# A change to a kernel

A Trainium2 kernel in raw Bass. Each change is traced through the code before it is run; then its result is given, and at the end why.

## The inputs

The reference program's inputs, by name, type and shape:

~~~text
x: float32 [4, 512, 512]
ctx_2048: float32 [4, 64, 512]
mask_BxS2_ik0: int32 [4, 64]
mask_BxS2_bf1: bool [4, 64]
L0_xattn_ln1_scale: float32 [512]
L0_xattn_ln1_offset: float32 [512]
L0_xattn_wq1: float32 [512, 2048]
L0_xattn_bq1: float32 [2048]
L0_xattn_wk1: float32 [512, 2048]
L0_xattn_bk1: float32 [2048]
L0_xattn_wv1: float32 [512, 2048]
L0_xattn_bv1: float32 [2048]
L0_xattn_wo1: float32 [2048, 512]
L0_xattn_bo1: float32 [512]
L0_xattn_bias_k1: float32 [1, 1, 16, 128]
L0_xattn_bias_v1: float32 [1, 1, 16, 128]
L0_xattn_ln2_scale: float32 [512]
L0_xattn_ln2_offset: float32 [512]
L0_xattn_wq2: float32 [512, 2048]
L0_xattn_bq2: float32 [2048]
L0_xattn_wk2: float32 [512, 2048]
L0_xattn_bk2: float32 [2048]
L0_xattn_wv2: float32 [512, 2048]
L0_xattn_bv2: float32 [2048]
L0_xattn_wo2: float32 [2048, 512]
L0_xattn_bo2: float32 [512]
L0_xattn_bias_k2: float32 [1, 1, 16, 128]
L0_xattn_bias_v2: float32 [1, 1, 16, 128]
L0_xattn_ln_mlp_scale: float32 [512]
L0_xattn_ln_mlp_offset: float32 [512]
L0_xattn_w_fc1: float32 [512, 2048]
L0_xattn_b_fc1: float32 [2048]
L0_xattn_w_fc2: float32 [2048, 512]
L0_xattn_b_fc2: float32 [512]
L1_xattn_w_q: float32 [512, 512]
L1_xattn_w_k: float32 [512, 512]
L1_xattn_w_v: float32 [512, 512]
L1_xattn_w_o: float32 [512, 512]
L1_xattn_alpha: float32 []
L2_xattn_q_w: float32 [512, 512]
L2_xattn_q_b: float32 [512]
L2_xattn_kv_w: float32 [512, 1024]
L2_xattn_kv_b: float32 [1024]
L2_xattn_out_w: float32 [512, 512]
L2_xattn_out_b: float32 [512]
L2_xattn_postnorm_w: float32 [512]
L2_xattn_mlp_w1: float32 [512, 2048]
L2_xattn_mlp_b1: float32 [2048]
L2_xattn_mlp_w2: float32 [2048, 512]
L2_xattn_mlp_b2: float32 [512]
L3_xattn_ln1_w: float32 [512]
L3_xattn_ln1_b: float32 [512]
L3_xattn_q_w: float32 [512, 512]
L3_xattn_q_b: float32 [512]
L3_xattn_k_w: float32 [512, 512]
L3_xattn_k_b: float32 [512]
L3_xattn_v_w: float32 [512, 512]
L3_xattn_v_b: float32 [512]
L3_xattn_cproj_w: float32 [512, 512]
L3_xattn_cproj_b: float32 [512]
L3_xattn_ln2_w: float32 [512]
L3_xattn_ln2_b: float32 [512]
L3_xattn_fc_w: float32 [512, 2048]
L3_xattn_fc_b: float32 [2048]
L3_xattn_proj_w: float32 [2048, 512]
L3_xattn_proj_b: float32 [512]
~~~

## The kernel

This version passes the check below. Parts that the changes do not touch are left out, as marked.

~~~python
from contextlib import ExitStack
import concourse.bass as bass
from concourse import mybir
F32 = mybir.dt.float32
F32R = mybir.dt.float32r
I32 = mybir.dt.int32
U8 = mybir.dt.uint8
ALU = mybir.AluOpType
ACT = mybir.ActivationFunctionType
AX = mybir.AxisListType
P = 128
B = 4
S = 512
# ... lines 14 to 22 left out
H = 16
HK0 = 128
HG = 4
HD = D // H
BLOCKS = {}
def _count_blocks():
    at = 0
# ... lines 30 to 62 left out
    def sbuf(self, name, shape, dt, ctx=None):
        return (ctx or self.ctx).enter_context(self.nc.sbuf_tensor(name, shape, dt))
# ... lines 65 to 74 left out
        at = COLUMNS[name] + j
# ... lines 76 to 117 left out
def normalise_stage(n, tag, src, scale, offset, kind, eps, parts=None, plain=None, first_block=None, src_dram=None, preload=()):
    nc = n.nc
    RING = 2 * KT
    with ExitStack() as mem:
# ... lines 122 to 127 left out
        scaled = n.sbuf(f"{tag}_scaled", [P, RING if parts else 1, D], F32, mem)
# ... lines 129 to 132 left out
        rows_ready, tile_turned = n.sem(f"{tag}_rows_ready"), n.sem(f"{tag}_turned_ready")
# ... lines 134 to 159 left out
        def _(dve):
# ... lines 161 to 166 left out
            def rows_of(c):
# ... lines 168 to 170 left out
                if kind == "none":
# ... lines 172 to 175 left out
                    last.then_inc(rows_ready, 1)
# ... lines 177 to 181 left out
                if kind == "rms":
                    link(dve.tensor_tensor(second[:, half, :], mean_var[:, half, :, 0], mean_var[:, half, :, 0], ALU.mult))
                    link(dve.tensor_tensor(second[:, half, :], second[:, half, :], mean_var[:, half, :, 1], ALU.add))
                    dve.tensor_scalar(second[:, half, :], second[:, half, :], eps, None, ALU.add).then_inc(variance_ready, 1)
                else:
                    dve.tensor_scalar(second[:, half, :], mean_var[:, half, :, 1], eps, None, ALU.add).then_inc(variance_ready, 1)
            def scale_rows(c):
# ... lines 189 to 200 left out
                last.then_inc(rows_ready, 1)
            def split(c):
                hi, lo = parts
                for k in range(KT):
# ... lines 205 to 207 left out
                    dve.tensor_tensor(lo[:, k, here], scaled[:, i % RING, :], hi[:, k, here].bitcast(F32),
# ... lines 209 to 222 left out
        def _(pe):
            for c in range(B):
                pe.wait_ge(rows_ready, c + 1)
# ... lines 226 to 233 left out
        def _(act):
# ... lines 235 to 237 left out
            def turned_out(c):
                for k in range(KT):
# ... lines 240 to 242 left out
                    outs = [plain[:, k, here]] if plain is not None else [parts[0][:, k, here], scaled[:, i % RING, :]]
                    if parts and i >= RING:
                        act.wait_ge(split_done, i - RING + 1)
# ... lines 246 to 255 left out
def add_bias(n, pool, row, added):
    for t in range(TILES):
        pool.tensor_tensor(n.x[:, t, :], n.x[:, t, :], row[:, :], ALU.add).then_inc(added, 1)
def l0_attention_stage(n, tag, norm, blocks, bias_row):
    nc = n.nc
    K1 = C + 1
    W = HG * K1
# ... lines 263 to 265 left out
    with ExitStack() as mem:
# ... lines 267 to 280 left out
        total = n.sbuf(f"{tag}_total", [P, 2, TPB * HG], F32, mem)
# ... lines 282 to 295 left out
        s = {k: n.sem(f"{tag}_{k}") for k in (
            "wk_loaded", "wv_loaded", "wq_loaded", "wo_loaded", "biases_loaded", "learnt_zeroed", "bias_added",
            "prep_done", "prep_out", "logits_done", "logits_read", "shifted", "exped", "chain",
            "probs_ready", "turned_done", "turned_out", "turned_hi", "map_hi", "map_split", "out_done", "out_added", "learnt_stored", "learnt_p_stored", "learnt_loaded",
# ... lines 300 to 329 left out
        def _(pe):
            pe.sem_inc(s["turned_done"], 4)
            pe.sem_inc(s["out_done"], 8)
# ... lines 333 to 380 left out
            def turn(g, b):
                pe.wait_ge(s["probs_ready"], g * B + b + 1)
                for pair in range(HG // 2):
                    pe.wait_ge(s["turned_out"], 2 * (g * B + b) + pair + 1)
                    for j in range(TPB):
                        last = pe.transpose(turned[:, pair, j * P:(j + 1) * P],
                                            probs[:, b % 2, j, 2 * pair:2 * pair + 2, :].rearrange("p h c -> p (h c)"),
                                            n.ident[:, :])
                    last.then_inc(s["turned_done"], 1)
            def out_tile(g, b, j):
# ... lines 391 to 394 left out
                pe.wait_ge(s["out_added"], TPB * (g * B + b) + j + 1)
                tokens = slice(j * P, (j + 1) * P)
                for pair in range(HG // 2):
                    last = product3(pe, added[:, j % 2, :],
                                    (probs_hi[:, b % 2, pair, tokens], probs_lo[:, b % 2, pair, tokens]),
                                    (map_hi[:, pair, b, :], map_lo[:, pair, b, :]), pair == 0, pair == HG // 2 - 1)
                last.then_inc(s["out_done"], 1)
# ... lines 402 to 427 left out
            for t in range(TILES):
                if t % TPB == 0:
                    pe.wait_ge(s["turned_out"], 2 * groups + t // TPB + 3)
                pe.wait_ge(s["out_added"], TPB * groups + t + 1)
                pe.matmul(added[:, t % 2, :], learnt_T[:, t, :], learnt_map[:, :], start=True, stop=True)\
                    .then_inc(s["out_done"], 1)
        @block.scalar
        def _(act):
# ... lines 436 to 481 left out
            def turned_copies(g, b):
                act.wait_ge(s["out_done"], TPB * (g * B + b) + 4)
                for pair in range(HG // 2):
                    act.wait_ge(s["turned_done"], 2 * (g * B + b) + pair + 5)
                    act.copy(probs_hi[:, b % 2, pair, :], turned[:, pair, :]).then_inc(s["turned_hi"], 1)
# ... lines 487 to 498 left out
            for first in (0, LOW, AGAIN):
                act.dma_start(learnt_raw[first:first + H, :], scratch).then_inc(s["learnt_loaded"], 16)
            act.wait_ge(s["out_done"], TPB * (H // HG) * B + 8)
# ... lines 502 to 506 left out
        def _(dve):
            dve.sem_inc(s["logits_read"], 1)
            dve.sem_inc(s["out_added"], 2)
            dve.sem_inc(s["learnt_p_stored"], 16)
            LINKS = 3
            def shift(g, b, between=lambda step: None):
                dve.wait_ge(s["logits_done"], g * B + b + 1)
                flat = soft[:, b % 2, :, :, :].rearrange("p t h c -> p t (h c)")
                add = query_bias[:, b, :, :].rearrange("p h c -> p (h c)").unsqueeze(1).to_broadcast([P, TPB, W])
                dve.tensor_tensor(flat, wide[:, :, 0:W], add, ALU.add).then_inc(s["logits_read"], 1)
# ... lines 517 to 524 left out
            def normalise(g, b):
                rows = soft[:, b % 2, :, :, :].rearrange("p t h c -> p (t h) c")
                dve.wait_ge(s["exped"], g * B + b + 1)
                dve.tensor_reduce(total[:, b % 2, :], rows, AX.X, ALU.add).then_inc(s["chain"], 1)
                dve.wait_ge(s["chain"], LINKS * (g * B + b) + 2)
                dve.reciprocal(inverse[:, b % 2, :], total[:, b % 2, :]).then_inc(s["chain"], 1)
# ... lines 531 to 539 left out
            def split_map(g):
                for pair in range(HG // 2):
                    dve.wait_ge(s["prep_out"], g * PREP + MAPS + (pair + 1) * CTOK // C)
                    whole = whole_map[pair]
                    dve.tensor_copy(map_hi[:, pair, :, :], whole).then_inc(s["map_hi"], 1)
                    dve.wait_ge(s["map_hi"], g * (HG // 2) + pair + 1)
                    dve.tensor_tensor(map_lo[:, pair, :, :], whole, map_hi[:, pair, :, :].bitcast(F32), ALU.subtract)\
                        .then_inc(s["map_split"], 1)
            def split_probs(g, b):
                for pair in range(HG // 2):
                    dve.wait_ge(s["turned_hi"], 2 * (g * B + b) + pair + 1)
                    dve.tensor_tensor(probs_lo[:, b % 2, pair, :], turned[:, pair, :], probs_hi[:, b % 2, pair, :].bitcast(F32),
                                      ALU.subtract).then_inc(s["turned_out"], 1)
            def add_out(at, t):
                dve.wait_ge(s["bias_added"], t + 1)
                dve.wait_ge(s["out_done"], at + 9)
                dve.tensor_tensor(n.x[:, t, :], added[:, t % 2, :], n.x[:, t, :], ALU.add).then_inc(s["out_added"], 1)
            def add_outs(g, b, first, end):
                for j in range(first, end):
# ... lines 559 to 594 left out
def l1_attention_stage(n, tag, turned_x, weights, preload):
    nc = n.nc
    SCALE = float(D) ** -0.5
    with ExitStack() as mem:
# ... lines 599 to 605 left out
        top, total, inverse = (n.sbuf(f"{tag}_{w}", [P, 2, TPB], F32, mem) for w in ("top", "total", "inverse"))
# ... lines 607 to 613 left out
        s = {k: n.sem(f"{tag}_{k}") for k in ("prep_done", "prep_out", "logits_done", "chain", "shifted", "exped",
                                              "probs_ready", "turned_done", "turned_out", "out_done", "out_added")}
# ... lines 616 to 623 left out
        def _(pe):
# ... lines 625 to 661 left out
            for b in range(B):
# ... lines 663 to 671 left out
                for j in range(TPB):
                    t = b * TPB + j
                    if t >= 2:
                        pe.wait_ge(s["out_added"], t - 1)
                    pe.matmul(added[:, t % 2, :], probs_T[:, b % 2, j * P:(j + 1) * P], value_map[:, b, :], start=True, stop=True)\
                        .then_inc(s["out_done"], 1)
        @block.scalar
        def _(act):
# ... lines 680 to 688 left out
            for b in range(B):
# ... lines 690 to 692 left out
                if b >= 2:
                    act.wait_ge(s["out_done"], (b - 1) * TPB)
                act.copy(probs_T[:, b % 2, :], turned[0:C, b % 2, :]).then_inc(s["turned_out"], 1)
        @block.vector
        def _(dve):
            def softmax(b):
# ... lines 699 to 706 left out
                dve.tensor_reduce(total[:, u, :], soft[:, u, :, :], AX.X, ALU.add).then_inc(s["chain"], 1)
                dve.wait_ge(s["chain"], 3 * b + 2)
                dve.reciprocal(inverse[:, u, :], total[:, u, :]).then_inc(s["chain"], 1)
                dve.wait_ge(s["chain"], 3 * b + 3)
                if b >= 2:
                    dve.wait_ge(s["turned_done"], b - 1)
                dve.tensor_tensor(probs[:, u, :, :], soft[:, u, :, :], inverse[:, u, :].unsqueeze(2).to_broadcast([P, TPB, C]),
                                  ALU.mult).then_inc(s["probs_ready"], 1)
            softmax(0)
            for b in range(B):
                for j in range(TPB):
                    t = b * TPB + j
                    dve.wait_ge(s["out_done"], t + 1)
                    dve.tensor_tensor(n.x[:, t, :], added[:, t % 2, :], n.x[:, t, :], ALU.add).then_inc(s["out_added"], 1)
                if b + 1 < B:
                    softmax(b + 1)
def l2_attention_stage(n, tag, weights):
    nc = n.nc
    KEYS = S + C
    CHUNKS = S // P + 1
    GROUPS = H // 4
    ALL = B * GROUPS
    TILES_OF = 4 * TPB
    RING = 3
    ROW, LAST = 96, 99
    INV = 1.0 / HD
    with ExitStack() as mem:
        wq, wk, wv, wo = weights
        bq_scaled = n.sbuf(f"{tag}_bq_scaled", [P, 16], F32, mem)
        bv_row, bo_row = n.sbuf(f"{tag}_bv_row", [P, D], F32, mem), n.sbuf(f"{tag}_bo_row", [P, D], F32, mem)
        keep = n.sbuf(f"{tag}_keep", [1, CTOK], I32, mem)
        mask = n.sbuf(f"{tag}_mask", [1, CTOK], F32R, mem)
        ones = n.sbuf(f"{tag}_ones", [P, HD], F32, mem)
        rows = n.sbuf(f"{tag}_rows", [P, TPB, D], F32, mem)
        source = n.sbuf(f"{tag}_source", [P, KT, KEYS], F32, mem)
        projected = n.sbuf(f"{tag}_projected", [P, 2, 2, KEYS], F32, mem)
        q_parts = n.sbuf(f"{tag}_q_parts", [P, 2, S], F32R, mem)
        k_parts = n.sbuf(f"{tag}_k_parts", [P, 2, KEYS], F32R, mem)
        q_stack = n.sbuf(f"{tag}_q_stack", [P, 2, 4, S], F32R, mem)
        k_stack = n.sbuf(f"{tag}_k_stack", [P, 2, 4, KEYS], F32R, mem)
# ... lines 747 to 753 stand in the diff
        inverse = n.sbuf(f"{tag}_inverse", [P, S], F32, mem)
        slot = n.psum(f"{tag}_slot", [P, 2, S], mem)
        ctx_slot = n.psum(f"{tag}_ctx_slot", [P, TPB, P], mem)
        slot_bank = (slot[:, 0, :], slot[:, 1, :], ctx_slot[:, :, :].rearrange("p t c -> p (t c)"))
        work = n.psum(f"{tag}_work", [P, 512], mem)
        across = n.psum(f"{tag}_across", [P, 2, S], mem)
        gathered = n.psum(f"{tag}_gathered", [P, S], mem)
        totals = n.psum(f"{tag}_totals", [P, S], mem)
        stack_loaded = [[n.sem(f"{tag}_stack{a}_{j}_loaded") for j in range(4)] for a in range(2)]
        mask_loaded = [n.sem(f"{tag}_mask{a}_loaded") for a in range(2)]
# ... lines 764 to 770 stand in the diff
        def bank_of(g, piece):
            if g == 0:
                return (work[:, :], slot_bank[0], slot_bank[1])[piece]
            if g == 1:
                return (slot_bank[2], work[:, :], slot_bank[0])[piece]
            return work[:, :]
        def loaded(g):
            return 16 * 6 * (g // 2 + 1)
        def turns(g):
            return g % GROUPS == 1 and g // GROUPS + 1 < B
        def tops_use(g):
            return sum(1 + 4 * CHUNKS + (KT if turns(h) else 0) for h in range(g))
        def across_use(g, c, j):
            return tops_use(g) + 1 + 4 * c + j + ((KT if c else j) if turns(g) else 0)
        def turn_use(g, k):
            return across_use(g, 0, k) + 1
        def keys_of(c):
            return slice(c * P, min((c + 1) * P, KEYS))
        def height(c):
            return P if c < CHUNKS - 1 else C
        block = mem.enter_context(nc.Block())
        @block.sync
        def _(sp):
            def load_stack(g):
                a, b, m = g % 2, g // GROUPS, g % GROUPS
                sp.wait_ge(s["parts_ready"], g + 1)
                if g >= 2:
                    sp.wait_ge(s["across_done"], tops_use(g - 1))
                if m < 2:
                    sp.dma_start(k_stack[ROW:ROW + 1, a, :, S:KEYS].bitcast(F32),
                                 mask[:, b * C:(b + 1) * C].bitcast(F32).unsqueeze(1).to_broadcast([1, 4, C])).then_inc(mask_loaded[a], 16)
                for j in range(4):
                    mine = slice(32 * j, 32 * j + 32)
                    for c in range(3):
                        third = slice(32 * c, 32 * c + 32)
                        sp.dma_start(q_stack[third, a, j, :].bitcast(F32), q_parts[mine, c // 2, :].bitcast(F32)).then_inc(stack_loaded[a][j], 16)
                        sp.dma_start(k_stack[third, a, j, :].bitcast(F32), k_parts[mine, c % 2, :].bitcast(F32)).then_inc(stack_loaded[a][j], 16)
            sp.dma_start(keep[:, :], n.dram["keep_l2"]).then_inc(s["consts_loaded"], 16)
            sp.dma_start(bv_row[:, :], n.row_broadcast(f"{tag}_bv")).then_inc(s["consts_loaded"], 16)
            sp.dma_start(bo_row[:, :], n.row_broadcast(f"{tag}_bo")).then_inc(s["consts_loaded"], 16)
            sp.wait_ge(s["setup"], 2)
            sp.wait_ge(s["zeroed"], 5)
            load_stack(0)
            load_stack(1)
            for g in range(ALL):
                b = g // GROUPS
                if g + 2 < ALL:
                    load_stack(g + 2)
                if g % GROUPS == GROUPS - 1:
                    sp.wait_ge(s["out_added"], TPB * (b + 1))
                    sp.dma_start(n.dram["l2_rows"][:, b * TPB:(b + 1) * TPB, :], rows[:, :, :]).then_inc(s["rows_stored"], 16)
            sp.wait_ge(s["rows_stored"], 16 * B)
        @block.gpsimd
        def _(pool):
            pool.tensor_copy(source[:, :, S:KEYS], n.ctx_f[:, :, 0:C]).then_inc(s["ctx_ready"], 1)
            pool.wait_ge(s["ctx_ready"], 1)
            pool.memset(q_stack[ROW:ROW + 1, :, :, :].bitcast(F32), 1.0).then_inc(s["zeroed"], 1)
            pool.memset(k_stack[ROW:P, :, :, :].bitcast(F32), 1.0).then_inc(s["zeroed"], 1)
            pool.wait_ge(s["zeroed"], 2)
            pool.memset(k_stack[ROW:ROW + 1, :, :, :].bitcast(F32), 0.0).then_inc(s["zeroed"], 1)
            pool.wait_ge(s["zeroed"], 3)
            pool.memset(top_parts[:, :, :, :], 0.0).then_inc(s["zeroed"], 1)
            pool.wait_ge(s["zeroed"], 4)
# ... lines 834 to 846 stand in the diff
                for j in range(4):
                    pool.wait_ge(stack_loaded[(g - 1) % 2][j], loaded(g - 1))
                pool.tensor_copy(q_parts[:, 0, :], q)
                pool.tensor_copy(k_parts[:, 0, :], k).then_inc(s["parts_high"], 1)
                pool.wait_ge(s["parts_high"], g + 1)
                pool.tensor_tensor(q_parts[:, 1, :], q, q_parts[:, 0, :].bitcast(F32), ALU.subtract)
# ... lines 853 to 865 stand in the diff
                    for t in range(TPB):
                        pool.tensor_tensor(rows[:, t, :], n.x[:, b * TPB + t, :], bo_row[:, :], ALU.add).then_inc(s["rows_ready"], 1)
        @block.tensor
        def _(pe):
            def turn_first():
                for k, bank in enumerate((slot_bank[0], slot_bank[1], slot_bank[2], work[:, :])):
                    for j in range(TPB):
                        last = pe.transpose(bank[:, j * P:(j + 1) * P], n.x[:, j, k * P:(k + 1) * P], n.ident[:, :])
                    last.then_inc(s["input_turned"], 1)
            def turn_next(g, k):
                b, use = g // GROUPS + 1, turn_use(g, k)
                pe.wait_ge(s["across_read"], use - 1)
                for j in range(TPB):
                    last = pe.transpose(across[:, use % 2, j * P:(j + 1) * P], n.x[:, b * TPB + j, k * P:(k + 1) * P], n.ident[:, :])
                last.then_inc(s["across_done"], 1)
            def project_q(g, blocks=range(KT)):
                m = g % GROUPS
                for k in blocks:
                    if k == 0:
                        if g < GROUPS:
                            pe.wait_ge(s["source_ready"], KT)
                        else:
                            pe.wait_ge(s["across_read"], turn_use(GROUPS * (g // GROUPS) - 3, KT - 1) + 1)
                        if g >= 2:
                            pe.wait_ge(s["k1_out"], g)
                            pe.wait_ge(s["k0_out"], g)
                    last = pe.matmul(bank_of(g, 0), wq[:, k, m * P:(m + 1) * P], source[:, k, 0:S], start=k == 0, stop=k == KT - 1)
                    if k == KT - 1:
                        last.then_inc(s["q_done"], 1)
            def project_k0(g, blocks=range(KT)):
                m = g % GROUPS
                for k in blocks:
                    if k == 0:
                        pe.wait_ge(s["q_out"], 1 if g < 2 else g + 1)
                    last = pe.matmul(bank_of(g, 1), wk[:, k, m * P:(m + 1) * P], source[:, k, 0:S],
                                     start=k == 0, stop=k == KT - 1)
                    if k == KT - 1:
                        last.then_inc(s["k0_done"], 1)
            def project_k1(g, blocks=range(KT)):
# ... lines 905 to 922 left out
            def project_values(b):
# ... lines 924 to 929 left out
                for c in range(CHUNKS):
                    if c >= 3:
                        pe.wait_ge(s["values_out"], CHUNKS * b + c - 2)
                    for k in range(KT):
                        last = pe.matmul(slot_bank[VALUE_BANK[c]][0:height(c), :], source[:, k, keys_of(c)], wv[:, k, :],
                                         start=k == 0, stop=k == KT - 1)
                    last.then_inc(s["values_done"], 1)
            def project_out(b):
                pe.wait_ge(s["mixed_ready"], GROUPS * (b + 1))
                for t in range(TPB):
                    if b + 1 < B and t < 3:
                        pe.wait_ge(s["values_out"], CHUNKS * (b + 1) + t + 3)
                    if t == 3:
                        pe.wait_ge(s["out_added"], TPB * b + 1)
# ... lines 944 to 946 left out
                    last.then_inc(s["out_done"], 1)
            def logits(g, i):
# ... lines 949 to 951 left out
                if i == 0:
                    pe.wait_ge(mask_loaded[g % 2], 16 * (g // GROUPS + 1))
                    if g == 0:
                        pe.wait_ge(s["values_out"], CHUNKS)
                    elif g % GROUPS == 1 and g > 1:
                        pe.wait_ge(s["values_out"], CHUNKS * (g // GROUPS + 1))
                        pe.wait_ge(s["out_added"], TPB * (g // GROUPS))
                if at >= 2:
                    pe.wait_ge(s["top_ready"], at - 1)
                pe.matmul(slot[:, i % 2, :], q_stack[0:ROW + 1, g % 2, j, t * P:(t + 1) * P],
                          k_stack[0:ROW + 1, g % 2, j, 0:S], start=True, stop=True).then_inc(s["logits_done"], 1)
                if t == 2:
                    pe.wait_ge(s["ctx_top_ready"], 4 * g + j)
                    for u in range(TPB):
                        last = pe.matmul(ctx_slot[:, u, 0:C], q_stack[0:ROW + 1, g % 2, j, u * P:(u + 1) * P],
                                         k_stack[0:ROW + 1, g % 2, j, S:KEYS], start=True, stop=True)
                    last.then_inc(s["ctx_logits_done"], 1)
            def turn_tops(g):
                use = tops_use(g)
                pe.wait_ge(s["top_split"], g + 1)
                if use:
                    pe.wait_ge(s["across_read"], use - 1)
                for t in range(TPB):
                    last = pe.transpose(across[:, use % 2, t * P:(t + 1) * P],
                                        top_parts[:, t, :, :].rearrange("p h c -> p (h c)"), n.ident[:, :])
                last.then_inc(s["across_done"], 1)
            def logits_across(g, c, j):
                use = across_use(g, c, j)
                pe.wait_ge(s["across_read"], use if c == 0 and j == 0 else use - 1)
                pe.matmul(across[0:height(c), use % 2, :], k_stack[0:LAST, g % 2, j, keys_of(c)], q_stack[0:LAST, g % 2, j, :],
                          start=True, stop=True).then_inc(s["across_done"], 1)
            def mix(g, c):
                m, tall = g % GROUPS, height(c)
                if c == 0:
                    pe.wait_ge(s["values_out"], CHUNKS * (g // GROUPS + 1))
                    pe.wait_ge(s["mixed_ready"], g)
                    pe.wait_ge(s["ones_ready"], 1)
                pe.wait_ge(s["across_read"], across_use(g, c, 3) + 1)
                for j in range(4):
# ... lines 991 to 1007 stand in the diff
            project_k1(0)
            project_q(1)
            project_k0(1)
            project_k1(1)
            project_values(0)
            for i in range(TILES_OF):
                logits(0, i)
                project_extra(2, i)
            project_extra(2, 16)
            project_extra(2, 17)
            turn_tops(0)
            for g in range(ALL):
                for c in range(TPB):
                    for j in range(4):
                        logits_across(g, c, j)
                        if g + 1 < ALL:
                            logits(g + 1, TPB * c + j)
                        if g + 3 < ALL:
# ... lines 1026 to 1031 stand in the diff
                    if c == 3:
                        mix(g, 2)
                for j in range(4):
                    logits_across(g, TPB, j)
                    if g + 3 < ALL:
                        project_extra(g + 3, TILES_OF + j)
                if g + 1 < ALL:
                    turn_tops(g + 1)
                mix(g, 3)
                mix(g, 4)
# ... lines 1042 to 1047 stand in the diff
            act.mul(bq_scaled[:, 0:GROUPS], n.columns[:, COLUMNS[f"{tag}_bq"]:COLUMNS[f"{tag}_bq"] + GROUPS], INV).then_inc(s["setup"], 1)
            act.wait_ge(s["setup"], 2)
            def take_first():
                for k, bank in enumerate((slot_bank[0], slot_bank[1], slot_bank[2], work[:, :])):
                    act.wait_ge(s["input_turned"], k + 1)
                    act.copy(source[:, k, 0:S], bank).then_inc(s["source_ready"], 1)
            def take_next(g, k):
                use = turn_use(g, k)
                act.wait_ge(s["across_done"], use + 1)
                act.copy(source[:, k, 0:S], across[:, use % 2, :]).then_inc(s["across_read"], 1)
            def take_q(g):
                act.wait_ge(s["q_done"], g + 1)
                if g >= 2:
                    act.wait_ge(s["parts_ready"], g - 1)
                act.activation(projected[:, g % 2, 0, 0:S], bank_of(g, 0), ACT.Identity, bias=bq_scaled[:, g % GROUPS:g % GROUPS + 1],
                               scale=INV).then_inc(s["q_out"], 1)
            def take_k0(g):
                act.wait_ge(s["k0_done"], g + 1)
                act.activation(projected[:, g % 2, 1, 0:S], bank_of(g, 1), ACT.Identity, bias=n.col(f"{tag}_bk", g % GROUPS))\
                    .then_inc(s["k0_out"], 1)
            def take_k1(g):
                act.wait_ge(s["k1_done"], g + 1)
                act.activation(projected[:, g % 2, 1, S:KEYS], bank_of(g, 2)[:, 0:C], ACT.Identity, bias=n.col(f"{tag}_bk", g % GROUPS))\
                    .then_inc(s["k1_out"], 1)
            def take_tops(g):
                use = tops_use(g)
                act.wait_ge(s["across_done"], use + 1)
                for j in range(4):
                    last = act.copy(q_stack[ROW:LAST, g % 2, j, :], across[32 * j:32 * j + LAST - ROW, use % 2, :])
                last.then_inc(s["across_read"], 1)
# ... lines 1078 to 1087 stand in the diff
                    act.activation(weighed[0:height(c), (CHUNKS * g + c) % RING, j, :], across[0:height(c), use % 2, :], ACT.Exp)\
                        .then_inc(s["across_read"], 1)
                    if turns(g) and c == 0:
                        take_next(g, j)
            take_first()
            for g in range(3):
                take_q(g)
                take_k0(g)
                take_k1(g)
            take_tops(0)
            for g in range(ALL):
                for c in range(CHUNKS):
                    exps(g, c)
                    if g + 3 < ALL and c == (1 if turns(g) else 0):
                        take_q(g + 3)
                    if g + 3 < ALL and c == (3 if turns(g) else 2):
                        take_k0(g + 3)
                if g + 1 < ALL:
                    take_tops(g + 1)
                if g + 3 < ALL:
                    take_k1(g + 3)
        @block.vector
        def _(dve):
            dve.wait_ge(s["consts_loaded"], 16 * 3)
            dve.tensor_scalar(mask[:, :], keep[:, :], 0.0, -1e30, ALU.is_equal, ALU.mult).then_inc(s["setup"], 1)
            dve.wait_ge(s["zeroed"], 5)
            def split(g):
                q, k = projected[:, g % 2, 0, 0:S], projected[:, g % 2, 1, :]
                dve.wait_ge(s["k1_out"], g + 1)
                if g:
                    for j in range(4):
                        dve.wait_ge(stack_loaded[(g - 1) % 2][j], loaded(g - 1))
                dve.tensor_copy(q_parts[:, 0, :], q)
                dve.tensor_copy(k_parts[:, 0, :], k).then_inc(s["parts_high"], 1)
                dve.wait_ge(s["parts_high"], g + 1)
                dve.tensor_tensor(q_parts[:, 1, :], q, q_parts[:, 0, :].bitcast(F32), ALU.subtract)
                dve.tensor_tensor(k_parts[:, 1, :], k, k_parts[:, 0, :].bitcast(F32), ALU.subtract).then_inc(s["parts_ready"], 1)
            def take_values(b):
                for c in range(CHUNKS):
                    dve.wait_ge(s["values_done"], CHUNKS * b + c + 1)
                    dve.tensor_tensor(values[0:height(c), c, :], slot_bank[VALUE_BANK[c]][0:height(c), :], bv_row[0:height(c), :], ALU.add)\
                        .then_inc(s["values_out"], 1)
            def maximum(g, i):
                j, t = i // TPB, i % TPB
                dve.wait_ge(s["logits_done"], TILES_OF * g + i + 1)
                dve.tensor_reduce(top[:, t, j:j + 1], slot[:, i % 2, :], AX.X, ALU.max, negate=True).then_inc(s["top_ready"], 1)
                if t == TPB - 1:
                    dve.wait_ge(s["ctx_logits_done"], 4 * g + j + 1)
                    dve.tensor_reduce(ctx_top[:, :, j], ctx_slot[:, :, 0:C], AX.X, ALU.max, negate=True).then_inc(s["ctx_top_ready"], 1)
            def split_tops(g):
                dve.wait_ge(s["top_ready"], TILES_OF * (g + 1))
                dve.wait_ge(s["ctx_top_ready"], 4 * (g + 1))
                dve.tensor_tensor(top[:, :, :], top[:, :, :], ctx_top[:, :, :], ALU.min).then_inc(s["top_whole"], 1)
                dve.wait_ge(s["top_whole"], g + 1)
                if g:
                    dve.wait_ge(s["across_done"], tops_use(g - 1) + 1)
                dve.tensor_copy(top_parts[:, :, :, 1].bitcast(F32R), top[:, :, :]).then_inc(s["top_high"], 1)
                dve.wait_ge(s["top_high"], g + 1)
                dve.tensor_tensor(top_parts[:, :, :, 2], top[:, :, :], top_parts[:, :, :, 1], ALU.subtract).then_inc(s["top_split"], 1)
# ... lines 1147 to 1156 stand in the diff
                dve.tensor_tensor(mixed[:, m, :], gathered[:, :], inverse[:, :], ALU.mult).then_inc(s["mixed_ready"], 1)
            def add_out(b):
                dve.wait_ge(s["rows_ready"], TPB * (b + 1))
                for t in range(TPB):
                    dve.wait_ge(s["out_done"], TPB * b + t + 1)
                    dve.tensor_tensor(rows[:, t, :], slot_bank[OUT_BANK[t]], rows[:, t, :], ALU.add).then_inc(s["out_added"], 1)
            split(0)
            take_values(0)
            split(1)
            for i in range(TILES_OF):
                maximum(0, i)
            split_tops(0)
            for g in range(ALL):
                m, b = g % GROUPS, g // GROUPS
                late = g % GROUPS != 0
# ... lines 1172 to 1179 stand in the diff
                    split_tops(g + 1)
                if m == GROUPS - 1:
                    for quarter in range(4):
                        invert(g, quarter)
                    normalise(g)
                    if b + 1 < B:
                        take_values(b + 1)
                    add_out(b)
def l3_attention_stage(n, tag, norm, weights, bias_row):
    nc = n.nc
    SCALE = float(HD) ** -0.5
    LEAST = -3.4028234663852886e38
    GROUPS, PAIRS = H // 4, H // 2
    PREP = GROUPS + B
    with ExitStack() as mem:
        wq, wk, wv, wo = weights
        bv_row = n.sbuf(f"{tag}_bv_row", [P, D], F32, mem)
        keep_raw = n.sbuf(f"{tag}_keep_raw", [P, CTOK], U8, mem)
        keep = n.sbuf(f"{tag}_keep", [P, CTOK], F32, mem)
        dropped = n.sbuf(f"{tag}_dropped", [P, CTOK], F32, mem)
        least = n.sbuf(f"{tag}_least", [P, CTOK], F32, mem)
        least_b = n.sbuf(f"{tag}_least_b", [P, C], F32, mem)
        keys = n.sbuf(f"{tag}_keys", [P, GROUPS, B, 4, C], F32, mem)
        all_values = n.sbuf(f"{tag}_all_values", [P, B, PAIRS, P], F32, mem)
        values = n.sbuf(f"{tag}_values", [P, PAIRS, P], F32, mem)
        queries = n.sbuf(f"{tag}_queries", [P, GROUPS, S], F32, mem)
        probs = n.sbuf(f"{tag}_probs", [P, TPB, H, C], F32, mem)
        top, total, inverse = (n.sbuf(f"{tag}_{w}", [P, TPB, H], F32, mem) for w in ("top", "total", "inverse"))
        probs_T = n.sbuf(f"{tag}_probs_T", [P, PAIRS, S], F32, mem)
        mixed = n.sbuf(f"{tag}_mixed", [P, GROUPS, S], F32, mem)
        rows = n.sbuf(f"{tag}_rows", [P, TPB, D], F32, mem)
        work = n.psum(f"{tag}_work", [P, 2, 512], mem)
        score = n.psum(f"{tag}_score", [P, 2, H * C], mem)
        turned = n.psum(f"{tag}_turned", [P, 2, S], mem)
        s = {k: n.sem(f"{tag}_{k}") for k in (
            "bv_loaded", "keep_loaded", "zeroed", "bias_added", "mask_ready", "prep_done", "prep_read", "least_b_loaded", "values_loaded",
            "rows_loaded", "rows_stored", "work_done", "work_read", "logits_done", "logits_read", "chain", "shifted",
            "exped", "probs_ready", "turned_done", "turned_out", "projected_done", "rows_added")}
        WORK = 2 * GROUPS
        block = mem.enter_context(nc.Block())
        @block.sync
        def _(sp):
            sp.dma_start(keep_raw[:, :], n.dram["keep_l3"].to_broadcast([P, CTOK])).then_inc(s["keep_loaded"], 16)
            sp.dma_start(bv_row[:, :], n.row_broadcast(f"{tag}_bv")).then_inc(s["bv_loaded"], 16)
            sp.wait_ge(s["mask_ready"], 1)
            sp.wait_ge(s["bias_added"], TILES)
            sp.wait_ge(s["prep_read"], 4 * GROUPS + 2 * B)
            def load_mask(b):
                sp.dma_start(least_b[:, :], least[:, bass.ds(b * C, C)]).then_inc(s["least_b_loaded"], 16)
            def load_values(b):
                sp.dma_start(values[:, :, :], all_values[:, bass.ds(b, 1), :, :]).then_inc(s["values_loaded"], 16)
            def batch(b, more):
                x_b = n.x[:, bass.ds(sp.snap(b * TPB) if more else b * TPB, TPB), :]
                sp.wait_ge(s["rows_stored"], 16 * b + 16)
# ... lines 1234 to 1241 left out
                sp.dma_start(x_b, rows[:, :, :]).then_inc(s["rows_stored"], 16)
# ... lines 1243 to 1247 left out
            sp.wait_ge(s["rows_stored"], 16 * B + 16)
# ... lines 1249 to 1255 left out
        def _(pe):
# ... lines 1257 to 1289 left out
            def turn(b, pair):
                if pair == 0:
                    pe.wait_ge(s["probs_ready"], (b + 1) * TPB)
                pe.wait_ge(s["turned_out"], b * PAIRS + pair + 1)
                for t in range(TPB):
                    last = pe.transpose(turned[:, pair % 2, t * P:(t + 1) * P],
                                        probs[:, t, 2 * pair:2 * pair + 2, :].rearrange("p h c -> p (h c)"), n.ident[:, :])
# ... lines 1297 to 1336 left out
        def _(act):
# ... lines 1338 to 1351 left out
            def batch(b, more):
# ... lines 1353 to 1358 left out
                for m in range(GROUPS):
                    for half in range(2):
                        pair = 2 * m + half
                        act.wait_ge(s["turned_done"], b * PAIRS + pair + 1)
                        act.copy(probs_T[:, pair, :], turned[:, half, :]).then_inc(s["turned_out"], 1)
# ... lines 1364 to 1371 left out
        def _(dve):
            dve.sem_inc(s["logits_read"], 2)
            dve.sem_inc(s["rows_added"], 2 + TPB)
            dve.sem_inc(s["rows_stored"], 16)
# ... lines 1376 to 1378 left out
            dve.tensor_scalar(keep[:, :], dropped[:, :], -1.0, 1.0, ALU.mult, ALU.add).then_inc(s["chain"], 1)
# ... lines 1380 to 1382 left out
            for m in range(GROUPS):
                dve.wait_ge(s["prep_done"], m + 1)
                for j in range(4):
                    mine = slice(32 * j, 32 * j + 32)
                    dve.scalar_tensor_tensor(keys[mine, m, :, j, :], work[mine, m % 2, 0:CTOK].rearrange("p (b c) -> p b c", b=B),
                                             n.col(f"{tag}_bk", m)[mine, :], keep[mine, :].rearrange("p (b c) -> p b c", b=B),
                                             ALU.add, ALU.mult).then_inc(s["prep_read"], 1)
            dve.wait_ge(s["bv_loaded"], 16)
            for b in range(B):
                dve.wait_ge(s["prep_done"], GROUPS + b + 1)
                for odd in range(2):
# ... lines 1394 to 1397 left out
                    for c in range(2):
                        at = c * P + (2 * c + odd) * HD
                        instruction = dve.tensor_tensor(out[:, :, at:at + HD], source[:, :, c, odd, :], bias[:, :, c, odd, :],
                                                        ALU.add)
# ... lines 1402 to 1404 left out
            def shift(b, t):
# ... lines 1406 to 1409 left out
                dve.tensor_tensor(probs[:, t, :, :], score[:, u, :].rearrange("p (h c) -> p h c", h=H),
                                  least_b[:, :].unsqueeze(1).to_broadcast([P, H, C]), ALU.add).then_inc(s["logits_read"], 1)
# ... lines 1412 to 1416 left out
            def normalise(b, t):
                before = min(3 * t + 2, 3 * TPB - 2)
                dve.wait_ge(s["exped"], b * TPB + t + 1)
                dve.tensor_reduce(total[:, t, :], probs[:, t, :, :], AX.X, ALU.add).then_inc(s["chain"], 1)
                dve.wait_ge(s["chain"], b * LINKS + BEFORE + before + 1)
                dve.reciprocal(inverse[:, t, :], total[:, t, :]).then_inc(s["chain"], 1)
# ... lines 1423 to 1425 left out
            def add(b, t):
# ... lines 1427 to 1429 left out
                dve.tensor_tensor(rows[:, t, :], work[:, t % 2, :], rows[:, t, :], ALU.add).then_inc(s["rows_added"], 1)
# ... lines 1431 to 1439 left out
            with dve.Fori(0, B - 1) as b:
                softmax(b + 1, lambda t: add(b, t))
            for t in range(TPB):
                add(B - 1, t)
def mlp_stage(n, tag, scale, offset, row, first, second, bias, activation, kind="layer", eps=1e-5, src_dram=None, out_dram=None):
    nc = n.nc
    with ExitStack() as mem:
# ... lines 1447 to 1462 left out
        rows_ready, tile_turned = n.sem(f"{tag}_rows_ready"), n.sem(f"{tag}_turned")
# ... lines 1464 to 1475 left out
        def _(sp):
# ... lines 1477 to 1481 left out
            sp.dma_start(raw1[:, :, :], n.block(first, 0)).then_inc(raw1_loaded, 16)
# ... lines 1483 to 1488 left out
            for f in range(1, FB):
                sp.wait_ge(w1_ready, f)
                sp.dma_start(raw1[:, :, :], n.block(first, f)).then_inc(raw1_loaded, 16)
# ... lines 1492 to 1499 left out
        def _(pool):
# ... lines 1501 to 1510 left out
            for t in range(TILES):
                pool.tensor_tensor(n.x[:, t, :], n.x[:, t, :], bias_row[:, :], ALU.add).then_inc(bias_added, 1)
        @block.tensor
        def _(pe):
            def turn(c):
                pe.wait_ge(rows_ready, c + 1)
# ... lines 1517 to 1608 left out
        def _(dve):
# ... lines 1610 to 1617 left out
            def moments(c):
# ... lines 1619 to 1624 left out
                if kind == "rms":
                    link(dve.tensor_tensor(second_moment[:, c, :], mean_var[:, c, :, 0], mean_var[:, c, :, 0], ALU.mult))
                    link(dve.tensor_tensor(second_moment[:, c, :], second_moment[:, c, :], mean_var[:, c, :, 1], ALU.add))
                    dve.tensor_scalar(second_moment[:, c, :], second_moment[:, c, :], eps, None, ALU.add).then_inc(variance_ready, 1)
                else:
                    dve.tensor_scalar(second_moment[:, c, :], mean_var[:, c, :, 1], eps, None, ALU.add).then_inc(variance_ready, 1)
            def scale_rows(c):
# ... lines 1632 to 1641 left out
                last.then_inc(rows_ready, 1)
# ... lines 1643 to 1668 left out
            def add_downs(f, c):
                for j in range(TPB):
# ... lines 1671 to 1674 left out
                    dve.tensor_tensor(n.x[:, t, :], down[:, j, :], n.x[:, t, :], ALU.add).then_inc(down_added, 1)
# ... lines 1676 to 1794 left out
~~~

## The check

Each version is built for the chip and then run in the instruction-level simulator with its race detector on. The run must end, and the outputs must be finite and agree with the reference within bounds. A version can fail by a data race, a semaphore race, a deadlock, NaN or inf, wrong values, a read of memory that it has not written, or a refusal by the build. The simulator fills memory that was never written with NaN and refuses most reads of bytes that still belong to an earlier tile.

## Change 1, to the kernel above

~~~diff
--- before.py
+++ after.py
@@ -747,7 +747,7 @@
         values = n.sbuf(f"{tag}_values", [P, CHUNKS, D], F32, mem)
         mixed = n.sbuf(f"{tag}_mixed", [P, GROUPS, S], F32, mem)
         weighed = n.sbuf(f"{tag}_weighed", [P, RING, 4, S], F32, mem)
-        paired = n.sbuf(f"{tag}_paired", [P, 4, S], F32, mem)
+        summed = n.sbuf(f"{tag}_summed", [P, 4, S], F32, mem)
         top = n.sbuf(f"{tag}_top", [P, TPB, 4], F32, mem)
         ctx_top = n.sbuf(f"{tag}_ctx_top", [P, TPB, 4], F32, mem)
         top_parts = n.sbuf(f"{tag}_top_parts", [P, TPB, 4, 32], F32, mem)
@@ -764,7 +764,7 @@
         s = {k: n.sem(f"{tag}_{k}") for k in (
             "consts_loaded", "setup", "zeroed", "ones_ready", "input_turned", "source_ready", "ctx_ready", "q_done", "k0_done", "k1_done", "q_out",
             "k0_out", "k1_out", "parts_high", "parts_ready", "logits_done", "top_ready", "ctx_logits_done", "ctx_top_ready", "top_whole", "top_high", "top_split", "across_done", "across_read",
-            "values_done", "values_out", "mix_done", "inverse_ready", "mixed_ready", "out_done", "out_added", "pair_summed", "rows_ready", "rows_stored")}
+            "values_done", "values_out", "mix_done", "inverse_ready", "mixed_ready", "out_done", "out_added", "chunk_summed", "totals_done", "rows_ready", "rows_stored")}
         VALUE_BANK = (0, 1, 2, 0, 1)
         OUT_BANK = (2, 0, 1, 2)
         EXTRA = (((0, 1, 2, 3), (6, 7, 8, 9), (13, 14, 16, 17)), ((4, 5, 6, 7), (9, 10, 11, 12), (16, 17, 18, 19)))
@@ -834,13 +834,16 @@
             pool.memset(top_parts[:, :, :, 0:1], 1.0).then_inc(s["zeroed"], 1)
             pool.memset(ones[:, :], 1.0).then_inc(s["ones_ready"], 1)
             pool.wait_ge(s["consts_loaded"], 16 * 3)
-            def add_pair(g, pair):
-                first = CHUNKS * g + 2 * pair
-                pool.wait_ge(s["across_read"], across_use(g, 2 * pair + 1, 3) + 1)
-                if g or pair:
-                    pool.wait_ge(s["mix_done"], CHUNKS * g + 3 if pair else CHUNKS * g)
-                pool.tensor_tensor(paired[:, :, :], weighed[:, first % RING, :, :], weighed[:, (first + 1) % RING, :, :], ALU.add)\
-                    .then_inc(s["pair_summed"], 1)
+            def add_chunk(g, c):
+                at, tall = CHUNKS * g + c, height(c)
+                pool.wait_ge(s["across_read"], across_use(g, c, 3) + 1)
+                if c == 1 and g:
+                    pool.wait_ge(s["totals_done"], g)
+                if c > 1:
+                    pool.wait_ge(s["chunk_summed"], (CHUNKS - 1) * g + c - 1)
+                so_far = summed[0:tall, :, :] if c > 1 else weighed[0:tall, (at - 1) % RING, :, :]
+                pool.tensor_tensor(summed[0:tall, :, :], so_far, weighed[0:tall, at % RING, :, :], ALU.add)\
+                    .then_inc(s["chunk_summed"], 1)
             def split(g):
                 q, k = projected[:, g % 2, 0, 0:S], projected[:, g % 2, 1, :]
                 pool.wait_ge(s["k1_out"], g + 1)
@@ -853,13 +856,15 @@
                 pool.tensor_tensor(k_parts[:, 1, :], k, k_parts[:, 0, :].bitcast(F32), ALU.subtract).then_inc(s["parts_ready"], 1)
             for g in range(ALL):
                 b = g // GROUPS
-                add_pair(g, 0)
+                add_chunk(g, 1)
+                add_chunk(g, 2)
                 if g + 2 < ALL:
                     split(g + 2)
                 if turns(g):
                     pool.wait_ge(s["k1_done"], GROUPS * (b + 1))
                     pool.tensor_copy(source[:, :, S:KEYS], n.ctx_f[:, :, (b + 1) * C:(b + 2) * C]).then_inc(s["ctx_ready"], 1)
-                add_pair(g, 1)
+                add_chunk(g, 3)
+                add_chunk(g, 4)
                 if g % GROUPS == 0:
                     if b:
                         pool.wait_ge(s["rows_stored"], 16 * b)
@@ -991,17 +996,14 @@
                     at = (4 * m + j) * HD
                     last = pe.matmul(gathered[32 * j:32 * j + 32, :], values[0:tall, c, at:at + HD],
                               weighed[0:tall, (CHUNKS * g + c) % RING, j, :], start=c == 0, stop=c == CHUNKS - 1)
-                    if j == 3 and c in (0, 1, 3):
-                        last.then_inc(s["mix_done"], 1)
-                if c == 4:
-                    for j in range(4):
-                        pe.matmul(totals[32 * j:32 * j + 32, :], ones[0:tall, :], weighed[0:tall, (CHUNKS * g + c) % RING, j, :],
-                                  start=False, stop=False)
-                if c in (2, 4):
-                    pe.wait_ge(s["pair_summed"], 2 * g + c // 2)
-                    for j in range(4):
-                        last = pe.matmul(totals[32 * j:32 * j + 32, :], ones[:, :], paired[:, j, :], start=c == 2, stop=c == 4)
-                    last.then_inc(s["mix_done"], 1)
+                last.then_inc(s["mix_done"], 1)
+            def total(g):
+                pe.wait_ge(s["chunk_summed"], (CHUNKS - 1) * (g + 1))
+                if g:
+                    pe.wait_ge(s["inverse_ready"], 4 * g)
+                for j in range(4):
+                    last = pe.matmul(totals[32 * j:32 * j + 32, :], ones[:, :], summed[:, j, :], start=True, stop=True)
+                last.then_inc(s["totals_done"], 1)
             turn_first()
             project_q(0)
             project_k0(0)
@@ -1026,6 +1028,8 @@
                             project_extra(g + 3, TPB * c + j)
                         if turns(g) and c == 0:
                             turn_next(g, j)
+                    if c == 0 and g % GROUPS:
+                        total(g - 1)
                     if c == 2:
                         mix(g, 0)
                         mix(g, 1)
@@ -1042,6 +1046,7 @@
                 if g % GROUPS == GROUPS - 1:
                     if g + 1 < ALL:
                         project_values(g // GROUPS + 1)
+                    total(g)
                     project_out(g // GROUPS)
         @block.scalar
         def _(act):
@@ -1078,10 +1083,10 @@
             def exps(g, c):
                 if CHUNKS * g + c >= RING:
                     act.wait_ge(s["mix_done"], CHUNKS * g + c - RING + 1)
-                if c == 3 or c == 4:
-                    act.wait_ge(s["pair_summed"], 2 * g + 1)
+                if c >= 3:
+                    act.wait_ge(s["chunk_summed"], (CHUNKS - 1) * g + 1)
                 elif g:
-                    act.wait_ge(s["pair_summed"], 2 * g)
+                    act.wait_ge(s["chunk_summed"], (CHUNKS - 1) * (g - 1) + c + 2)
                 for j in range(4):
                     use = across_use(g, c, j)
                     act.wait_ge(s["across_done"], use + 1)
@@ -1147,10 +1152,11 @@
             def invert(g, quarter):
                 here = slice(quarter * P, (quarter + 1) * P)
                 if quarter == 0:
-                    dve.wait_ge(s["mix_done"], CHUNKS * (g + 1))
+                    dve.wait_ge(s["totals_done"], g + 1)
                 dve.reciprocal(inverse[:, here], totals[:, here]).then_inc(s["inverse_ready"], 1)
             def normalise(g):
                 m, b = g % GROUPS, g // GROUPS
+                dve.wait_ge(s["mix_done"], CHUNKS * (g + 1))
                 dve.wait_ge(s["inverse_ready"], 4 * (g + 1))
                 if b and m == 0:
                     dve.wait_ge(s["out_done"], TPB * b)
@@ -1172,8 +1178,8 @@
                 for i in range(TILES_OF):
                     if g + 1 < ALL:
                         maximum(g + 1, i)
-                    if late and i in (1, 3, 5, 7):
-                        invert(g - 1, i // 2)
+                    if late and i in (5, 6, 7, 8):
+                        invert(g - 1, i - 5)
                     if late and i == 9:
                         normalise(g - 1)
                 if g + 1 < ALL:
~~~

### Trace

1. The hunks in order.
 - `paired` becomes `summed`, SBUF `[P, 4, S]` F32, the same size.
 - Semaphore `pair_summed` goes; `chunk_summed` and `totals_done` come.
 - Pool: `add_pair` becomes `add_chunk(g, c)` for c = 1..4, over `weighed` slots and `summed`.
 - Pool loop: `add_chunk` 1 and 2 come before `split(g + 2)`, 3 and 4 after.
 - PE: `mix` increments `mix_done` for every c; the `totals` matmuls move into a new `total(g)`.
 - PE loop: `total(g - 1)` after c == 0 when `g % GROUPS` is not 0.
 - PE loop: `total(g)` between `project_values` and `project_out` at a batch's last group.
 - ACT: the waits of `exps` move to `chunk_summed`.
 - DVE: `invert` waits on `totals_done`, `normalise` also on `mix_done`; the inverts move to i = 5..8.

2. Constants. `H` is 16, so `GROUPS = H // 4` is 4 and, with `B = 4`, `ALL` is 16. `CHUNKS = S // P + 1` is 5 and `RING` is 3. The last chunk has height `C`, the others P.

3. Does `summed` hold the whole sum, written before it is read? For c = 1, `so_far` is `weighed[0:tall, (at - 1) % RING]`, so chunks 0 and 1 fill all P rows. Chunks 2 and 3 add over P rows, and chunk 4 adds over `0:C`, leaving the upper rows with four chunks. `total` multiplies all P rows by `ones[:, :]`, which `ones_ready` covers through the earlier `mix`. The value is right and every row has been written.

4. Are Pool's accesses ordered? `add_chunk(g, 1)` waits `across_read >= across_use(g, 1, 3) + 1`, which covers chunk 0 as well, since ACT makes all these increments in its own order. For c = 2 the wait is `chunk_summed >= 4g + 1`, for c = 3 `4g + 2`, for c = 4 `4g + 3`: each in-place read follows the previous write's completion. For c = 1 and g > 0, `totals_done >= g` says that `total(g - 1)` has read `summed`. The two inputs and the output are SBUF tensors, which the Pool engine may use. This closes.

5. Does `exps` overwrite a `weighed` slot still being read? Chunk number n = 5g + c overwrites n - 3.
 - c = 3 replaces chunk 0 and c = 4 replaces chunk 1, both read by `add_chunk(g, 1)`: `chunk_summed >= 4g + 1` is right.
 - c = 0, 1, 2 replace chunks 2, 3, 4 of g - 1; the waits are `4(g - 1) + 2`, `+ 3`, `+ 4`, matching the additions that read them.
 - The PE reader is covered by `mix_done >= n - 2`. `mix` now increments once per chunk, 5 per group, in PE order, so the count still agrees.

6. Are the PSUM `totals` safe? `total(g)` waits `inverse_ready >= 4 * g`, all four quarters of g - 1, before it overwrites. `invert(g, 0)` waits `totals_done >= g + 1` and later quarters follow it on the DVE. Each j writes its own 32-partition quadrant with `start=True`, so the PSUM rule in the Trainium skill, that bits are cleared per bank and quadrant, is kept. `gathered` is now guarded in `normalise` by `mix_done >= 5(g + 1)`, and `mix(g, 0)` waits `mixed_ready >= g`. This closes.

7. Does the ordinary group progress? Take g = 1. PE issues `logits_across(1, 0, j)` and `logits(2, 0..3)`, then `total(0)`, which waits `chunk_summed >= 4`. Those four Pool additions need only the exps of group 0 and `split(2)`. The additions of group 0 need no `totals_done`. After `total(0)`, DVE at i = 5 finishes `maximum(2, 5)` and runs `invert(0, 0)`, up to i = 8, with `normalise(0)` at 9. PE issues `logits(2, 4..11)` in c = 1 and 2 before `mix(1, 0)` waits `mixed_ready >= 1`. DVE needs logits only up to index 9 for that, and the later logits wait only on maxima of indices two lower. So g = 1 proceeds, and g = 2 has the same shape. Meanwhile `add_chunk(1, 1)` waits `totals_done >= 1`, which PE supplies before it needs `exps(1, 3)`.

8. Does the batch's last group progress? Take g = 3, b = 0. PE's tail runs `turn_tops(4)`, `mix(3, 3)`, `mix(3, 4)`, then:
 `project_values(g // GROUPS + 1)`, which is `project_values(1)`, then `total(g)`, then `project_out`.
 In `project_values(1)` the loop has `if c >= 3: pe.wait_ge(s["values_out"], CHUNKS * b + c - 2)`. At c = 3 this is `values_out >= 5 * 1 + 1 = 6`. Who supplies the sixth increment? The printed producer is `take_values` on DVE, five per call. `take_values(0)` brings the count to 5; the sixth is the first of `take_values(1)`.

9. When does DVE reach `take_values(1)`? At iteration g = 3, m is 3, and the code runs `for quarter in range(4): invert(g, quarter)`, then `normalise(g)`, then `take_values(b + 1)`. `invert(3, 0)` now has `dve.wait_ge(s["totals_done"], g + 1)`, that is 4. The increments so far are `total(0)`, `total(1)`, `total(2)`, issued by PE in groups 1, 2 and 3: a count of 3. The fourth is `total(3)`, which stands on PE after `project_values(1)`.

10. The cycle: PE waits at c = 3 of `project_values(1)` for `values_out >= 6`; DVE must pass `invert(3, 0)` to give it; that waits for `totals_done >= 4`; `total(3)` is queued behind the waiting PE instruction. Could the PE run `total(3)` ahead? The Trainium skill's TensorE page lets only weight loads be pulled ahead, and says that matmuls stay in program order, so the `totals_done` increment cannot precede that wait. Lines 924 to 929 of `project_values` are left out, but they precede the loop and the printed wait stands regardless. Before the change `invert` waited on `mix_done >= 20`, which `mix(3, 4)` met before `project_values`, so there was no cycle.

11. Other engines cannot break it. ACT and Pool make no printed increment of `values_out` or `totals_done`. Pool can finish its four additions for g = 3, and `add_chunk(4, 1)` then waits `totals_done >= 4` as well. ACT later stops for want of PE work. Nothing clears the two waits.

12. Weighing. The slots, sums and PSUM reuse traced in steps 3 to 6 are ordered, and groups 0 to 2 get through. The cycle at g = 3 does not depend on timing: it follows from the two program orders. The expected result is a hang at the end of the first batch, in the second layer's attention, before any output of that stage is complete.

Verdict before the run: it deadlocks (chance of passing: 3 in 100).

### Result

The version deadlocked.

~~~text
DeadlockException: Deadlock detected!
simulate(): machine quiescent with 45 timeline(s) still parked — deadlock:
  core 0 I-10171: parked on SemWait { wait: SyncWait { sync_type: semaphore, id: 132, ant_name: Some("l2_across_done"), wait_mode: sem_ge_imm, wait_value: Some(90), wait_reg: None }, receive_overhead_ns: 8 }
  core 0 I-11197: parked on SemWait { wait: SyncWait { sync_type: semaphore, id: 142, ant_name: Some("l2_totals_done"), wait_mode: sem_ge_imm, wait_value: Some(4), wait_reg: None }, receive_overhead_ns: 7 }
  core 0 I-6507: parked on SemWait { wait: SyncWait { sync_type: semaphore, id: 140, ant_name: Some("l2_out_added"), wait_mode: sem_ge_imm, wait_value: Some(4), wait_reg: None }, receive_overhead_ns: 0 }
  core 0 I-6887: parked on SemWait { wait: SyncWait { sync_type: semaphore, id: 133, ant_name: Some("l2_across_read"), wait_mode: sem_ge_imm, wait_value: Some(97), wait_reg: None }, receive_overhead_ns: 8 }
[cut]
~~~

## Trying a fix

Steps 8 to 10 found it. The parked `l2_totals_done` wait for 4 is `invert(3, 0)`; `l2_out_added` 4, `l2_across_done` 90 and `l2_across_read` 97 are SP, `exps(4, 0)` and `add_chunk(4, 1)` starving behind it. The repair must issue `total(g)` before `project_values`.

~~~diff
--- before.py
+++ after.py
@@ -1045,7 +1045,7 @@
                 mix(g, 4)
                 if g % GROUPS == GROUPS - 1:
+                    total(g)
                     if g + 1 < ALL:
                         project_values(g // GROUPS + 1)
-                    total(g)
                     project_out(g // GROUPS)
         @block.scalar
~~~

At g = 3 `total(3)` now needs `chunk_summed` 16, from Pool additions whose exps `mix(3, 4)` already awaited, and `inverse_ready` 12, which precedes the `mixed_ready` 3 awaited by `mix(3, 0)`. Neither needs `project_values(1)`, so `invert(3, 0)` and `take_values(1)` can follow. No count or buffer changes. The remaining risk is a race in the new sums that the hang hid; the traced waits cover those accesses, so a pass is expected. Chance of passing: 91 in 100.

The patched version passed the check.

The pass confirms that issuing `total(g)` first breaks the cycle; the patched version was not run on a chip. It cures the fault and keeps the new sums. It gives up letting `project_values` start while Pool finishes chunk 4's addition. The first try's "must issue `total(g)` before `project_values`" is too strong: as far as the printed lines show, `take_values(b + 1)` could instead go before the `invert` calls on DVE. That order rests on the left-out lines 924 to 929 holding no wait that needs those calls.

## Why change 1 failed

The rule comes from the code: an engine's instructions issue in program order, so an increment behind a blocked wait never comes. Before the change, the increment that released `invert` stood in `mix(g, 4)`, ahead of `project_values`, and so did not depend on `take_values(b + 1)`. A chip would hang too: the Trainium skill says that matmuls keep program order, and only weight loads are pulled ahead.

The trace in hindsight. Steps 8 to 10 decided it, and they hold.

Step 11 is false where it says "`add_chunk(4, 1)` then waits `totals_done >= 4` as well". That call first waits `across_read >= across_use(4, 1, 3) + 1`, which is 97 with KT = 4, and the message shows a wait at 97; so it never reaches the other wait. The verdict did not rest on this.

Step 7 is false where it says "the later logits wait only on maxima of indices two lower". At t = 2, `logits` also waits `ctx_top_ready >= 4 * g + j`. That count comes from the context maximum at t = 3 of the previous j, three indices lower, so the progress it argues for still holds.

Step 12 is wrong in saying "the second layer's attention": the parked semaphores belong to `l2`, the third of the attention stages numbered from `l0`. The verdict did not rest on this.

The result and the patched version's pass together settle that the cycle closes despite the lines of `project_values` that are left out. The patched version leaves the slots, sums and PSUM reuse of steps 3 to 6 untouched, and its pass agrees with them in the simulator.

To carry over. When the increment that a consumer waits for moves to a later place on another engine, follow the program order of both engines: an increment queued behind a wait that needs the consumer's later work closes a cycle.
